# Attention phase: double-buffered key tile, with key and value projections moved to other head slots

A Trainium2 kernel in raw Bass, reviewed for correctness before it was run.

## The reference

~~~python
import numpy as np
import jax
import jax.numpy as jnp
def _softmax(x, axis=-1):
    return jax.nn.softmax(x, axis=axis)
def _gelu(x):
    return jax.nn.gelu(x, approximate=True)
def _silu(x):
    return jax.nn.silu(x)
def _sigmoid(x):
    return jax.nn.sigmoid(x)
def _layernorm(x, axis=-1, eps=1e-05):
    m = jnp.mean(x, axis=axis, keepdims=True)
    v = jnp.var(x, axis=axis, keepdims=True)
    return (x - m) / jnp.sqrt(v + eps)
def _scatter_add(tgt, idx, src, axis=0):
    return tgt.at[idx].add(src)
def _segment_sum(src, seg, n):
    return jax.ops.segment_sum(src, seg, n)
kernel_name = 'mk_prb_d1_jaxref_r4_da2450'
def setup_inputs(seed: int=0):
    np.random.seed(seed)
    _w = jnp.asarray
    def _L0_attn_setup():
        import jax, jax.numpy as jnp
        import numpy as np
        EMBED_DIM = 256
        NUM_HEADS = 16
        HEAD_DIM = EMBED_DIM // NUM_HEADS
        def _sinusoid_pos_emb(seq_len, dim):
            pos = jnp.arange(seq_len, dtype=jnp.float32)
            idx = jnp.arange(dim // 2, dtype=jnp.float32)
            inv_freq = 1.0 / 10000.0 ** (2.0 * idx / dim)
            ang = pos[:, None] * inv_freq[None, :]
            return jnp.concatenate([jnp.sin(ang), jnp.cos(ang)], axis=-1)
        def _relative_shift(x):
            b, h, s, _ = x.shape
            x = jnp.pad(x, ((0, 0), (0, 0), (0, 0), (1, 0)))
            x = x.reshape(b, h, s + 1, s)
            return x[:, :, 1:, :].reshape(b, h, s, s)
        key = jax.random.key(seed)
        ks = jax.random.split(key, 12)
        D = EMBED_DIM
        sc = 1.0 / np.sqrt(D)
        inp = {'x': jax.random.normal(ks[0], (2, 512, D), dtype=jnp.float32)}
        for i, name in enumerate(['Wq', 'Wk', 'Wv', 'Wp', 'Wo']):
            inp[name] = jax.random.normal(ks[1 + i], (D, D), dtype=jnp.float32) * sc
            inp['b' + name[1].lower()] = jnp.zeros((D,), dtype=jnp.float32)
        inp['u'] = jax.random.normal(ks[6], (1, NUM_HEADS, 1, HEAD_DIM), dtype=jnp.float32) * 0.05
        inp['v'] = jax.random.normal(ks[7], (1, NUM_HEADS, 1, HEAD_DIM), dtype=jnp.float32) * 0.05
        return inp
    _L0_attn_in = _L0_attn_setup()
    def _L0_ffn_setup():
        import jax, jax.numpy as jnp
        import numpy as np
        N, T, D = (4, 1024, 256)
        NUM_EXPERTS = 8
        EXPERT_CAP = 2.0
        MLP_RATIO = 4
        HIDDEN = MLP_RATIO * D
        key = jax.random.key(seed)
        k1, k2, k3, k4 = jax.random.split(key, 4)
        x = jax.random.normal(k1, (N, T, D), dtype=jnp.float32)
        gate_w = jax.random.truncated_normal(k2, -2.0, 2.0, (D, NUM_EXPERTS), dtype=jnp.float32) * 0.02
        w1 = jax.random.normal(k3, (NUM_EXPERTS, D, HIDDEN), dtype=jnp.float32) * 0.02
        w2 = jax.random.normal(k4, (NUM_EXPERTS, HIDDEN, D), dtype=jnp.float32) * 0.02
        return {'x': x, 'gate_w': gate_w, 'w1': w1, 'w2': w2}
    _L0_ffn_in = _L0_ffn_setup()
    _d = {'L0_attn_x': _L0_attn_in['x'], 'L0_attn_Wq': _L0_attn_in['Wq'], 'L0_attn_bq': _L0_attn_in['bq'], 'L0_attn_Wk': _L0_attn_in['Wk'], 'L0_attn_bk': _L0_attn_in['bk'], 'L0_attn_Wv': _L0_attn_in['Wv'], 'L0_attn_bv': _L0_attn_in['bv'], 'L0_attn_Wp': _L0_attn_in['Wp'], 'L0_attn_bp': _L0_attn_in['bp'], 'L0_attn_Wo': _L0_attn_in['Wo'], 'L0_attn_bo': _L0_attn_in['bo'], 'L0_attn_u': _L0_attn_in['u'], 'L0_attn_v': _L0_attn_in['v'], 'L0_ffn_gate_w': _L0_ffn_in['gate_w'], 'L0_ffn_w1': _L0_ffn_in['w1'], 'L0_ffn_w2': _L0_ffn_in['w2']}
    _x0 = _d['L0_attn_x']
    _d['L0_attn_x'] = jax.random.normal(jax.random.fold_in(jax.random.key(seed), 1), (32, 512, 256), dtype=_x0.dtype)
    del _x0
    return _d
def reference(L0_attn_x, L0_attn_Wq, L0_attn_bq, L0_attn_Wk, L0_attn_bk, L0_attn_Wv, L0_attn_bv, L0_attn_Wp, L0_attn_bp, L0_attn_Wo, L0_attn_bo, L0_attn_u, L0_attn_v, L0_ffn_gate_w, L0_ffn_w1, L0_ffn_w2):
    def _L0_attn_ref(x, Wq, bq, Wk, bk, Wv, bv, Wp, bp, Wo, bo, u, v):
        import jax, jax.numpy as jnp
        import numpy as np
        EMBED_DIM = 256
        NUM_HEADS = 16
        HEAD_DIM = EMBED_DIM // NUM_HEADS
        def _sinusoid_pos_emb(seq_len, dim):
            pos = jnp.arange(seq_len, dtype=jnp.float32)
            idx = jnp.arange(dim // 2, dtype=jnp.float32)
            inv_freq = 1.0 / 10000.0 ** (2.0 * idx / dim)
            ang = pos[:, None] * inv_freq[None, :]
            return jnp.concatenate([jnp.sin(ang), jnp.cos(ang)], axis=-1)
        def _relative_shift(x):
            b, h, s, _ = x.shape
            x = jnp.pad(x, ((0, 0), (0, 0), (0, 0), (1, 0)))
            x = x.reshape(b, h, s + 1, s)
            return x[:, :, 1:, :].reshape(b, h, s, s)
        B, S, D = x.shape
        H, P = (NUM_HEADS, HEAD_DIM)
        def heads(t):
            return t.reshape(B, S, H, P).transpose(0, 2, 1, 3)
        q = heads(x @ Wq + bq)
        k = heads(x @ Wk + bk)
        val = heads(x @ Wv + bv)
        pos = _sinusoid_pos_emb(S, D) @ Wp + bp
        pos = pos.reshape(S, H, P).transpose(1, 0, 2)
        content_score = jnp.einsum('bhsp,bhtp->bhst', q + u, k)
        pos_score = jnp.einsum('bhsp,htp->bhst', q + v, pos)
        pos_score = _relative_shift(pos_score)
        score = (content_score + pos_score) / jnp.sqrt(jnp.float32(P))
        weights = jax.nn.softmax(score, axis=-1)
        out = jnp.einsum('bhst,bhtp->bhsp', weights, val)
        out = out.transpose(0, 2, 1, 3).reshape(B, S, D)
        return out @ Wo + bo
    def _L0_ffn_ref(x, gate_w, w1, w2):
        import jax, jax.numpy as jnp
        import numpy as np
        N, T, D = (4, 1024, 256)
        NUM_EXPERTS = 8
        EXPERT_CAP = 2.0
        MLP_RATIO = 4
        HIDDEN = MLP_RATIO * D
        x = x.astype(jnp.float32)
        n, t, d = x.shape
        k = int(EXPERT_CAP * t / NUM_EXPERTS)
        scores = jnp.einsum('ntd,de->nte', x, gate_w)
        probs = jax.nn.softmax(scores, axis=-1)
        probs = jnp.transpose(probs, (0, 2, 1))
        g, m = jax.lax.top_k(probs, k)
        xin = jax.vmap(lambda xb, mb: xb[mb])(x, m)
        h = jax.nn.gelu(jnp.einsum('nekd,edf->nekf', xin, w1))
        h = jnp.einsum('nekf,efd->nekd', h, w2)
        weighted = g[..., None] * h
        flat_idx = (m + jnp.arange(n, dtype=m.dtype)[:, None, None] * t).reshape(-1)
        out = jnp.zeros((n * t, d), dtype=jnp.float32).at[flat_idx].add(weighted.reshape(-1, d))
        out = out.reshape(n, t, d)
        return out.astype(jnp.bfloat16)
    x = L0_attn_x
    xn = _layernorm(x, axis=-1)
    x = x + _L0_attn_ref(xn, L0_attn_Wq, L0_attn_bq, L0_attn_Wk, L0_attn_bk, L0_attn_Wv, L0_attn_bv, L0_attn_Wp, L0_attn_bp, L0_attn_Wo, L0_attn_bo, L0_attn_u, L0_attn_v) + _L0_ffn_ref(xn, L0_ffn_gate_w, L0_ffn_w1, L0_ffn_w2)
    return x
_drawn_inputs = setup_inputs
def setup_inputs(seed=0):
    import zlib
    import numpy as np
    out = dict(_drawn_inputs(seed))
    spreads = {'L0_attn_bq': (0.0, 0.747),
     'L0_attn_bk': (0.0, 0.8),
     'L0_attn_bv': (0.0, 0.1),
     'L0_attn_bp': (0.0, 0.8),
     'L0_attn_bo': (0.0, 0.1)}
    factors = {'L0_attn_u': 8.0, 'L0_attn_v': 8.0}
    for name, (base, spread) in spreads.items():
        noise = np.random.default_rng([zlib.crc32(name.encode()), seed]).standard_normal(out[name].shape)
        drawn = base * np.exp(spread * noise) if base else spread * noise
        out[name] = jnp.asarray(drawn.astype(out[name].dtype))
    for name, factor in factors.items():
        out[name] = (out[name] * factor).astype(out[name].dtype)
    return out
~~~

## The kernel before

This version passed the check below.

Parts that the change does not touch are left out, as marked.

~~~python
from contextlib import ExitStack
import numpy as np
import concourse.bass as bass
from concourse import mybir
ALU = mybir.AluOpType
ACT = mybir.ActivationFunctionType
F32 = mybir.dt.float32
F32R = mybir.dt.float32r
BF16 = mybir.dt.bfloat16
U32 = mybir.dt.uint32
AX_X = mybir.AxisListType.X
P = 128
D = 256
DC = D // P
B = 32
S = 512
TT = S // P
H = 16
HD = D // H
NQ = 4
QH = H // NQ
GH = 2
ROWS = P // GH
COPIES = ROWS // HD
MH = P // HD
NE = 8
F = 1024
FC = F // P
CAP = 2 * S // NE
HALF = B // 2
GB = 4
NG = B // GB
EPS = 1e-5
NEG = -3.0e38
FORMER = slice(0, P // 2)
LATER = slice(P // 2, P)
SPLITS = ((0, 0), (0, 1), (1, 0))
def wait(eng, sem, value):
    if isinstance(value, int) and value <= 0:
        return
    eng.wait_ge(sem, value)
def wait_alone(eng, sem, value):
# ... lines 43 to 54 left out
class Shared:
    def __init__(self, nc, ctx):
        def sb(name, words, dt=F32):
            return ctx.enter_context(nc.sbuf_tensor(name, [P, words], dt))
# ... lines 59 to 63 left out
        self.x_in = [ctx.enter_context(nc.semaphore(f"x_in{s}")) for s in range(2)]
        self.w1_in = ctx.enter_context(nc.semaphore("w1_in"))
        self.w2_in = ctx.enter_context(nc.semaphore("w2_in"))
    def weights(self):
        w1s = self.ring[:, 0:DC * F].rearrange("p (c f) -> p c f", c=DC)
        w2s = self.ring[:, DC * F:DC * F + FC * D].rearrange("p (c d) -> p c d", c=FC)
        return w1s, w2s
    def tokens(self):
        return self.gathered[:, :].rearrange("p (s k d) -> p s k d", s=2, k=GB)
def load_first(eng, w1, e, w1s):
    return eng.dma_start(w1s, w1[bass.ds(e, 1)].rearrange("o (c p) f -> p (o c) f", p=P))
def load_second(eng, w2, e, w2s):
    return eng.dma_start(w2s, w2[bass.ds(e, 1)].rearrange("o (c p) d -> p (o c) d", p=P))
def gather_tokens(pool, xn_d, picks, xg, e, g, k):
    return pool.indirect_dma_start(xg[:, g % 2, k], None, xn_d, bass.IndirectOffsetOnAxis(ap=picks[:, g * GB + k, e:e + 1], axis=0))
class Memory:
    def __init__(self, nc, ctx, phase):
        self.nc, self.ctx, self.phase = nc, ctx, phase
    def sb(self, name, shape, dt=F32):
        return self.ctx.enter_context(self.nc.sbuf_tensor(f"{self.phase}_{name}", shape, dt))
    def ps(self, name, shape):
        return self.ctx.enter_context(self.nc.psum_tensor(f"{self.phase}_{name}", shape, F32))
    def sem(self, name):
        return self.ctx.enter_context(self.nc.semaphore(f"{self.phase}_{name}"))
def shape_constants():
# ... lines 89 to 97 left out
    for head in range(QH):
        for kind in range(2):
            for copy in range(COPIES):
                column = head % GH * ROWS + copy * HD
                row = head * HD if picks_high[kind][copy] else P // 2 + head * HD
                spread[row:row + HD, kind, head // GH, column:column + HD] = np.eye(HD)
    return sinusoid, ident, first_row, spread
def attention_phase(nc, x, gate_w, w, w1, w2, consts, xn_d, xt_d, xs_d, att_d, sums_d, shared):
    sin_d, ident_d, first_row_d, spread_d = consts
    NS = 4
    PACK = P // 4
    EARLY = 3
    LEAD = 5
    LAG = 2
    NX = 8
    NW = 4
    BH = 2 * H
    QUADS = 2 * NQ
    GROUPS = BH // GH
    NG8 = H // GH
    TILES = BH // MH
    QUERIES, KEYS = 0, 1
    ITERS = B // 2
    with ExitStack() as ctx:
        m = Memory(nc, ctx, "att")
        ident, picks, chosen = shared.ident, shared.picks, shared.chosen
        w1s, w2s = shared.weights()
        xg = shared.tokens()
        spread = m.sb("spread", [P, 2, QH // GH, P], F32R)
        vectors = m.sb("vectors", [P, 5, DC])
        bias_q = m.sb("bias_q", [P, 2, DC])
        bv = m.sb("bv", [P, D])
        wqkv = m.sb("wqkv", [P, 2, 3, DC, D], F32R)
        pos = m.sb("pos", [P, NG8, S], F32R)
        shifted = m.sb("shifted", [P, NX, TT, S])
        wst = shifted[:, 1].rearrange("p t s -> p (t s)").rearrange("p (k c n) -> p k c n", k=4, c=DC)
        sinus = shifted[:, 0].rearrange("p t s -> p (t s)")[:, 0:DC * S].rearrange("p (c s) -> p c s", c=DC)
        flat = shifted[:, :, :, :].rearrange("p k t s -> p (k t s)")
        xin, xn, xts = (flat[:, k * NS * TT * D:(k + 1) * NS * TT * D] for k in range(1, 4))
        xin = xin.rearrange("p (n t d) -> p n t d", n=NS, t=TT)
        xn = xn.rearrange("p (n t d) -> p n t d", n=NS, t=TT)
        xts = xts.rearrange("p (n c s) -> p n c s", n=NS, c=DC)
        xt = m.sb("xt", [P, 2, 2, DC, S], F32R)
        xf = shared.gathered[:, 0:DC * S].rearrange("p (c s) -> p c s", c=DC)
        qn = m.sb("qn", [P, 2, S])
        qc = m.sb("qc", [P, 2, 2, S], F32R)
        kc = m.sb("kc", [P, 2, S], F32R)
        qu = m.sb("qu", [P, 2, S], F32R)
        qv = m.sb("qv", [P, 2, S], F32R)
        kd = m.sb("kd", [P, 2, S], F32R)
        val = m.sb("val", [P, 2, TT, H, HD + 1])
        xo = shared.ring[:, :].rearrange("p (k t c) -> p k t c", k=NW, t=TT)
        mn = m.sb("mn", [P, NX, TT])
        pt = m.sb("pt", [P, TT, S])
        osb = m.sb("osb", [P, 2, QH, P])
        rows = shared.gathered[:, DC * S:(DC + 2) * S].rearrange("p (h s) -> p h s", h=2)
        best = m.sb("best", [P, 2, CAP])
        first_row = m.sb("first_row", [P, 2])
        scores_t = pt[:, 0:2]
        probs = pt[:, 2:4].rearrange("p h (t r) -> p h t r", t=TT)
        small = osb[:, :, :, :].rearrange("p k h t -> p (k h t)")
        top, den, inv = (small[:, k * P:(k + 1) * P] for k in range(3))
        gw = small[:, 3 * P:3 * P + DC * (2 * PACK - NE)].rearrange("p (c n) -> p c n", c=DC)
        stats = small[:, 4 * P:4 * P + NS * TT * 6].rearrange("p (n t k) -> p n t k", n=NS, t=TT)
        mv = small[:, 5 * P:5 * P + NS * TT * 2].rearrange("p (n t k) -> p n t k", n=NS, t=TT)
        sd = small[:, 6 * P:6 * P + NS * TT].rearrange("p (n t) -> p n t", n=NS)
        rstd = small[:, 6 * P + NS * TT:6 * P + 2 * NS * TT].rearrange("p (n t) -> p n t", n=NS)
        eps = small[:, 7 * P:7 * P + 1]
        where = chosen[:, :].bitcast(U32).rearrange("p (h r) -> p h r", h=2)
        token = picks[:, :].bitcast(F32).rearrange("p (h r) -> p h r", h=2)
        quad = m.ps("quad", [P, 2, 2, S])
# ... lines 169 to 172 left out
        p3 = probs.rearrange("p h t (b e) -> p (h t b) e", e=NE)
        qn_k = qn[:, 1]
        op = m.ps("op", [P, S])
        mp = m.ps("mp", [P, S])
        bias_k, bias_p = vectors[:, 1], vectors[:, 2]
        gate_in = m.sem("gate_in")
# ... lines 179 to 223 left out
        qu_low = m.sem("qu_low")
        k_high = m.sem("k_high")
        k_low = m.sem("k_low")
        v_full = m.sem("v_full")
        v_ready = m.sem("v_ready")
# ... lines 229 to 231 left out
        qu_out = m.sem("qu_out")
        kd_full = m.sem("kd_full")
        kd_out = m.sem("kd_out")
        x_full = m.sem("x_full")
        x_out = m.sem("x_out")
        x_written = [m.sem(f"x_written{k}") for k in range(NX)]
        x_shifted = [m.sem(f"x_shifted{k}") for k in range(NX)]
        s_full = m.sem("s_full")
        added = m.sem("added")
        exp_done = m.sem("exp_done")
        t_full = m.sem("t_full")
        t_out_dve = m.sem("t_out_dve")
        t_out_act = m.sem("t_out_act")
        o_full = m.sem("o_full")
        o_out = m.sem("o_out")
        o_stored = [m.sem(f"o_stored{k}") for k in range(2)]
        def even_group(kk, last):
            g = kk // GH + 1
            return g if kk % GH == 0 and not (last and g >= GROUPS) else None
        def odd_group(kk, last):
            g = (kk + 7) // GH
            return g if kk % GH == 1 and not (last and g >= GROUPS) else None
        def query_tile(kk, last):
            t = (kk + 3) // MH + 1
            return t if kk % MH == 5 and not (last and t >= TILES) else None
        def key_tile(kk, last):
            t = (kk - 3) // MH + 1
            return t if kk % MH == 3 and not (last and t >= TILES) else None
        def values_at(kk, last):
            half = {9: 0, H - 1: 1}.get(kk % H)
            return (kk // H + 1, half) if half is not None and not (last and kk // H + 1 >= 2) else None
        def picks_at(i, kk):
            n = i * BH + kk if isinstance(i, int) and i < EARLY else 0
            return range(5 * (n - 1) // 4, 5 * n // 4) if n else ()
        def lists_at(i, kk):
            return isinstance(i, int) and i == EARLY - 1 and kk == H + 1
        def of_slot(kk):
            return kk % NX, kk // NX
        def of_head(kk):
            j = kk % GH
            return slice(j * ROWS, (j + 1) * ROWS)
        with nc.Block() as block:
            @block.sync
            def _(sp):
                def load_x(b):
                    sp.dma_start(xin[:, b % NS], x[b].rearrange("(p t) d -> p t d", t=TT)).then_inc(x_in[b % NS], 16)
                def store_xn(b):
                    sp.wait_ge(normed, b + 1)
                    sp.dma_start(xn_d[b * S:(b + 1) * S].rearrange("(p t) d -> p t d", t=TT), xn[:, b % NS]).then_inc(xn_stored[b % NS], 16)
                def store_xt(b):
                    sp.wait_ge(copied, b + 1)
                    sp.dma_start(xt_d[b], xts[:, b % NS]).then_inc(xt_stored[b % NS], 16)
                def load_xt(b):
                    wait_alone(sp, xt_low, b)
# ... lines 286 to 352 left out
            def _(pool):
# ... lines 354 to 357 left out
                def in_order(tile):
                    return tile.rearrange("p (q t) -> p t q", t=TT)
                def by_tile(tile):
                    return tile.rearrange("p (t q) -> p t q", t=TT)
                def split_queries(v, k, spread_full, high, low):
                    wait_alone(pool, spread_full, v * (MH // GH))
                    pool.tensor_copy(by_tile(qc[:, k, 0]), in_order(qn[:, k])).then_inc(high, 1)
                    wait_alone(pool, high, v * 3 + 1)
                    pool.tensor_tensor(by_tile(qc[LATER, k, 1]), in_order(qn[LATER, k]), by_tile(qc[LATER, k, 0].bitcast(F32)),
                                       ALU.subtract).then_inc(high, 1)
                    wait_alone(pool, high, v * 3 + 2)
                    pool.tensor_tensor(by_tile(qc[LATER, k, 0]), in_order(qn[FORMER, k]), by_tile(qc[FORMER, k, 0].bitcast(F32)),
                                       ALU.subtract).then_inc(low, 1)
                    wait_alone(pool, low, v + 1)
                    pool.tensor_copy(by_tile(qc[FORMER, k, 1]), in_order(qn[LATER, k])).then_inc(high, 1)
                    wait_alone(pool, high, v * 3 + 3)
                def with_v(i, t):
                    v = i * TILES + t
                    wait_alone(pool, q_kept, v * 2 + 2)
                    split_queries(v, 1, qv_full, qv_high, qv_low)
                def with_u(i, t):
                    v = i * TILES + t
                    wait_alone(pool, q_kept, v * 2 + 2)
                    split_queries(v, 0, qu_full, qu_high, qu_low)
                def keys(i, t):
                    v = i * TILES + t
                    wait_alone(pool, k_kept, v + 1)
                    wait_alone(pool, kd_full, v * (MH // GH))
                    pool.tensor_copy(kc[:, 0], qn_k).then_inc(k_high, 1)
                    wait_alone(pool, k_high, v * 3 + 1)
                    pool.tensor_tensor(kc[LATER, 1], qn_k[LATER], kc[LATER, 0].bitcast(F32), ALU.subtract).then_inc(k_high, 1)
                    wait_alone(pool, k_high, v * 3 + 2)
                    pool.tensor_tensor(kc[LATER, 0], qn_k[FORMER], kc[FORMER, 0].bitcast(F32), ALU.subtract).then_inc(k_low, 1)
                    wait_alone(pool, k_low, v + 1)
                    pool.tensor_copy(kc[FORMER, 1], qn_k[LATER]).then_inc(k_high, 1)
                    wait_alone(pool, k_high, v * 3 + 3)
                def split_xt(b, s):
                    wait_alone(pool, xt_in, (b + 1) * 16)
                    wait_alone(pool, q_full, (b - 1) * (H // MH))
                    wait_alone(pool, k_full, (b - 1) * (H // MH))
                    wait_alone(pool, v_full, (b - 1) * 2)
                    pool.tensor_copy(xt[:, s, 0], xf[:, :, :]).then_inc(xt_high, 1)
                    wait_alone(pool, xt_high, b + 1)
                    pool.tensor_tensor(xt[:, s, 1], xf[:, :, :], xt[:, s, 0].bitcast(F32), ALU.subtract).then_inc(xt_low, 1)
                def read_x(i, kk):
                    slot, turn = of_slot(kk)
                    wait_alone(pool, x_written[slot], (i * (BH // NX) + turn + 1) * 16)
                    wait_alone(pool, t_full, (i * BH + kk - NX + 1) * TT)
                    pool.dma_start(shifted[:, slot], xs_d[slot][S:S + S * S].rearrange("(p t c) -> p t c", t=TT, c=S)).then_inc(x_shifted[slot], 16)
                split_xt(0, 0)
                pool.wait_ge(p_out_dve, NG8 // 2)
                pool.wait_ge(p_out_act, NG8 // 2)
                with_v(0, 0)
                keys(0, 0)
                with_u(0, 0)
                pool.wait_ge(p_low, DC * 2)
                pool.wait_ge(w_low, 1)
                read_x(0, 0)
                for n in range(NS):
                    pool.wait_ge(xn_stored[n], 16 * (B // NS))
                    pool.wait_ge(xt_stored[n], 16 * (B // NS))
                read_x(0, 1)
                read_x(0, 2)
                with_v(0, 1)
                split_xt(1, 1)
                def body(i):
                    last = isinstance(i, int) and i == ITERS - 1
                    for kk in range(BH):
                        t = kk // MH + 1
                        if not (last and kk + LEAD - 2 >= BH):
                            read_x(i, kk + LEAD - 2)
                        if kk % MH == 4 and not (last and t >= TILES):
                            keys(i, t)
                        if kk % MH == 5 and not (last and t >= TILES):
                            with_u(i, t)
                        if kk % MH == 6 and t % 2 and not last:
                            split_xt(i * 2 + 2 + t // 2, t // 2)
                        if kk % MH == MH - 1 and not (last and t + 1 >= TILES):
                            with_v(i, t + 1)
                ends_apart(pool, ITERS, body)
                pool.wait_ge(picked, 2)
                pool.wait_ge(xt_low, B)
                for n in range(NS):
                    pool.wait_ge(xn_stored[n], 16 * (B // NS))
                by_batch = picks[:, :].rearrange("p (b e) -> p b e", e=NE)
                for g in range(2):
                    for k in range(GB):
                        gather_tokens(pool, xn_d, by_batch, xg, 0, g, k).then_inc(shared.x_in[g], 16)
            @block.scalar
            def _(act):
                act.wait_ge(eps_set, 1)
                def find_root(b):
                    act.wait_ge(aggr, (b + 1) * TT)
                    act.activation(sd[:, b % NS], mv[:, b % NS, :, 1], ACT.Sqrt, bias=eps).then_inc(root, 1)
                def copy_turned(b):
                    act.wait_ge(turned, b + 1)
# ... lines 454 to 457 left out
                def keep_positions(c):
                    act.wait_ge(p_full, c + 1)
                    act.activation(qc[:, c, 0], (mp, op)[c][:, :], ACT.Identity, bias=bias_p[:, c:c + 1]).then_inc(p_high, 1)
                    act.activation(qc[FORMER, c, 1], (mp, op)[c][LATER, :], ACT.Identity, bias=bias_p[LATER, c:c + 1]).then_inc(p_high, 1)
                def keep_queries(i, t):
                    v = i * TILES + t
                    act.wait_ge(q_full, v + 1)
                    wait(act, qu_high, v * 3)
                    wait(act, qu_low, v)
                    wait(act, qv_high, v * 3)
                    wait(act, qv_low, v)
                    wait(act, k_high, v * 3)
                    wait(act, k_low, v)
                    for k in range(2):
                        act.activation(qn[:, k], mp[:, :], ACT.Identity, bias=bias_q[:, k, t % DC:t % DC + 1]).then_inc(q_kept, 1)
                def keep_keys(i, t):
                    v = i * TILES + t
                    act.wait_ge(k_full, v + 1)
                    act.wait_ge(qv_low, v + 1)
                    act.wait_ge(qv_high, v * 3 + 3)
                    act.activation(qn_k, mp[:, :], ACT.Identity, bias=bias_k[:, t % DC:t % DC + 1]).then_inc(k_kept, 1)
                for b in range(B):
                    find_root(b)
# ... lines 481 to 497 left out
                copy_turned(B - 1)
                def x_evacuate(i, kk, half):
                    if half == 0 and not (isinstance(i, int) and i * BH + kk < NW):
                        slot, turn = of_slot(kk - NW)
                        act.wait_ge(x_written[slot], (i * (BH // NX) + turn + 1) * 16)
                    act.wait_ge(x_full, (i * BH + kk) * 2 + half + 1)
                    act.activation(xo[:, kk % NW, 2 * half:2 * half + 2, 1:S + 1], xp[:, :, :], ACT.Copy).then_inc(x_out, 1)
                def exponential(i, kk, t):
                    act.wait_ge(added, (i * BH + kk) * TT + t + 1)
# ... lines 507 to 563 left out
            def _(dve):
# ... lines 565 to 583 left out
                def position_lows(c):
                    dve.wait_ge(p_high, c * 2 + 1)
                    dve.scalar_tensor_tensor(qc[LATER, c, 1], (mp, op)[c][LATER, :], bias_p[LATER, c:c + 1], qc[LATER, c, 0].bitcast(F32), ALU.add,
                                             ALU.subtract).then_inc(p_low, 1)
                    dve.wait_ge(p_low, c * 2 + 1)
                    dve.scalar_tensor_tensor(qc[LATER, c, 0], (mp, op)[c][FORMER, :], bias_p[FORMER, c:c + 1], qc[FORMER, c, 0].bitcast(F32), ALU.add,
                                             ALU.subtract).then_inc(p_low, 1)
                def qv_evacuate(i, g):
                    v = i * GROUPS + g
                    dve.wait_ge(qv_full, v + 1)
                    wait(dve, x_full, (v - 1) * GH * 2)
                    dve.tensor_copy(qv[:, g % 2], mp[:, :]).then_inc(qv_out, 1)
                def qu_evacuate(i, g):
                    v = i * GROUPS + g
                    dve.wait_ge(qu_full, v + 1)
                    wait(dve, s_full, (v - 1) * GH * TT)
                    dve.tensor_copy(qu[:, g % 2], mp[:, :]).then_inc(qu_out, 1)
                def kd_evacuate(i, g):
                    v = i * GROUPS + g
                    dve.wait_ge(kd_full, v + 1)
                    wait(dve, s_full, (v - 1) * GH * TT)
                    dve.tensor_copy(kd[:, g % 2], mp[:, :]).then_inc(kd_out, 1)
                def stage_v(i, bb, half):
                    b = i * 2 + bb
                    dve.wait_ge(v_full, b * 2 + half + 1)
                    wait(dve, o_full, (b - 1) * H)
                    dve.tensor_tensor(val[:, bb % 2, 2 * half:2 * half + 2, :, 0:HD],
# ... lines 611 to 645 left out
                def keep_lists():
                    dve.wait_ge(back, 1)
                    dve.tensor_copy(picks[:, :], mp[:, 0:2 * P]).then_inc(picked, 1)
                    dve.tensor_copy(chosen[:, :], mp[:, 2 * P:4 * P]).then_inc(picked, 1)
                statistics(0)
                for b in range(B):
# ... lines 652 to 660 left out
                    if b == 6:
                        dve.wait_ge(w_high, 1)
                        dve.tensor_tensor(wqkv[:, 1], wst[:, 0:3], wqkv[:, 0].bitcast(F32), ALU.subtract).then_inc(w_low, 1)
                    if 7 <= b < 7 + NG8 // 2:
                        g = 2 * (b - 7)
                        dve.wait_ge(p_spread, g + 1)
                        dve.tensor_copy(pos[:, g], mp[:, :]).then_inc(p_out_dve, 1)
                    if b == 16:
                        dve.wait_ge(ones_set, 2)
# ... lines 670 to 682 left out
                over_experts = [P, B * TT, NE]
                dve.tensor_tensor(p3, g3, top.unsqueeze(2).to_broadcast(over_experts), ALU.subtract).then_inc(step, 1)
                qu_evacuate(0, 0)
                dve.wait_ge(exped, 1)
# ... lines 687 to 695 left out
                def body(i):
                    first = isinstance(i, int) and i == 0
                    last = isinstance(i, int) and i == ITERS - 1
                    for kk in range(BH):
# ... lines 700 to 704 left out
                        if turning:
                            t_evacuate(i, kk - LAG, 0)
                            t_evacuate(i, kk - LAG, 1)
                        if even is not None:
                            kd_evacuate(i, even)
                        if odd is not None:
                            qv_evacuate(i, odd)
                        add(i, kk, 3)
                        if not (last and kk == BH - 1):
                            add(i, kk + 1, 0)
                        if turning:
                            t_evacuate(i, kk - LAG, 2)
                        if even is not None:
                            qu_evacuate(i, even)
                        if values:
# ... lines 720 to 722 left out
                        for n in picks_at(i, kk):
                            if n < 6 * (CAP // 8):
                                pick(n)
                            elif n == 6 * (CAP // 8):
                                list_tokens()
                for i in range(EARLY):
# ... lines 729 to 736 left out
            def _(pe):
# ... lines 738 to 752 left out
                def project_positions(c):
                    for k in range(DC):
                        ins = pe.matmul((mp, op)[c][:, :], wst[:, 3, k, c * P:(c + 1) * P], sinus[:, k, :], start=(k == 0), stop=(k == DC - 1))
                    ins.then_inc(p_full, 1)
                def spread_out(bank, kind, g, stacked):
                    half = g % (MH // GH) // (QH // GH)
                    return pe.matmul(bank, spread[:, kind, g % (QH // GH), :], stacked[:, half], start=True, stop=True)
                def spread_positions(g):
                    if g % 2:
                        wait(pe, p_out_act, g // 2)
                    else:
                        wait(pe, p_out_dve, g // 2)
                    c = g * GH // MH
                    spread_out((mp, op)[g % 2][:, :], KEYS, g, qc[:, c]).then_inc(p_spread, 1)
                def project(k, t, sem):
                    s = t // DC % 2
                    for n, (wi, xi) in enumerate(SPLITS):
                        for c in range(DC):
                            ins = pe.matmul(mp[:, :], wqkv[:, wi, k, c, t % DC * P:(t % DC + 1) * P], xt[:, s, xi, c, :],
                                            start=(n == 0 and c == 0), stop=(n == 2 and c == DC - 1))
                    ins.then_inc(sem, 1)
# ... lines 774 to 776 left out
                def project_k(i, t):
                    project(1, t, k_full)
                def project_v(i, bb, half):
                    s = bb % 2
                    for t in range(2):
                        tok = (2 * half + t) * P
                        for n, (wi, xi) in enumerate(SPLITS):
                            for c in range(DC):
                                ins = pe.matmul(mp[:, t * D:(t + 1) * D], xt[:, s, xi, c, tok:tok + P], wqkv[:, wi, 2, c, :],
                                                start=(n == 0 and c == 0), stop=(n == 2 and c == DC - 1))
                    ins.then_inc(v_full, 1)
                def spread_qv(i, g):
                    v = i * TILES + g // (MH // GH)
                    pe.wait_ge(qv_low, v + 1)
                    pe.wait_ge(qv_high, v * 3 + 3)
                    spread_out(mp[:, :], QUERIES, g, qc[:, 1]).then_inc(qv_full, 1)
                def spread_qu(i, g):
                    v = i * TILES + g // (MH // GH)
                    pe.wait_ge(qu_low, v + 1)
                    pe.wait_ge(qu_high, v * 3 + 3)
                    spread_out(mp[:, :], QUERIES, g, qc[:, 0]).then_inc(qu_full, 1)
                def spread_kd(i, g):
                    t = g // (MH // GH)
                    pe.wait_ge(k_low, i * TILES + t + 1)
                    pe.wait_ge(k_high, (i * TILES + t) * 3 + 3)
                    spread_out(mp[:, :], KEYS, g, kc).then_inc(kd_full, 1)
                def odd_done(i, kk, last):
                    v_done = i * 4 + 2 + 2 * ((kk + 1) // H) + (1 if (kk + 1) % H > 9 else 0)
                    if kk % MH == 5 and query_tile(kk, last) is not None:
                        pe.wait_ge(q_kept, (i * TILES + query_tile(kk, last) + 1) * 2)
                    elif kk % MH == 3 and key_tile(kk, last) is not None:
                        pe.wait_ge(k_kept, i * TILES + key_tile(kk, last) + 1)
                    elif values_at(kk, last):
                        pe.wait_ge(v_ready, v_done)
                    elif lists_at(i, kk):
                        pe.wait_ge(picked, 2)
                    elif odd_group(kk, last) is not None:
                        pe.wait_ge(qv_out, i * GROUPS + odd_group(kk, last) + 1)
                def position(i, kk, t):
                    n = i * BH + kk
                    if t == 0:
                        pe.wait_ge(qv_out, i * GROUPS + kk // GH + 1)
                    if t % 2 == 0:
                        wait(pe, x_out, n * 2 + t // 2)
                    rows = of_head(kk)
                    ins = pe.matmul(xp[:, t % 2, :], qv[rows, kk // GH % 2, t * P:(t + 1) * P], pos[rows, kk // GH % NG8, :], start=True, stop=True)
                    if t % 2:
                        ins.then_inc(x_full, 1)
                def content(i, kk, t):
                    n = i * BH + kk
                    if t == 0:
                        pe.wait_ge(qu_out, i * GROUPS + kk // GH + 1)
                        pe.wait_ge(kd_out, i * GROUPS + kk // GH + 1)
                    wait(pe, added, n * TT + t - 1)
                    rows = of_head(kk)
                    pe.matmul(sp_[:, t % 2, :], qu[rows, kk // GH % 2, t * P:(t + 1) * P], kd[rows, kk // GH % 2, :],
                              start=True, stop=True).then_inc(s_full, 1)
                def scores(i, kk, half, last):
                    for t in (2 * half, 2 * half + 1):
                        ck, ct = (kk, t + 1) if t < TT - 1 else (kk + 1, 0)
                        if not (last and ck >= BH):
                            content(i, ck, ct)
                        if not (last and kk + LEAD >= BH):
                            position(i, kk + LEAD, t)
                def turn(i, kk, c):
                    n = i * BH + kk
                    pe.wait_ge(exp_done, (n + 1) * TT)
                    if c == 1:
                        wait(pe, t_out_act, n)
                    else:
                        wait(pe, t_out_dve, n * (TT - 1) + max(c - 1, 0))
                    for t in range(TT):
                        ins = pe.transpose(tp[:, c % 2, t * P:(t + 1) * P], shifted[:, kk % NX, t, c * P:(c + 1) * P], ident[:, :])
                    ins.then_inc(t_full, 1)
                def times_values(i, kk):
# ... lines 852 to 855 left out
                    for c in range(TT):
                        if c < TT - 1:
                            pe.wait_ge(t_out_dve, n * (TT - 1) + c + 1)
                        else:
                            pe.wait_ge(t_out_act, n + 1)
                        for t in range(TT):
# ... lines 862 to 985 left out
CONST_LOADS = 3 + 4 + 5 + 1
def ffn_phase(nc, x, Wo, bo, w1, w2, xn_d, shared, ffn_d, att_d, sums_d, inv_d, mid_d, out):
    MIX = 1
    with ExitStack() as ctx:
# ... lines 990 to 1063 left out
        with nc.Block() as block:
# ... lines 1065 to 1173 left out
            def _(act):
                def split_w1(e, f):
# ... lines 1176 to 1178 left out
                    act.activation(w1p[:, 0, :, cols], w1s[:, :, cols], ACT.Copy).then_inc(w1_high, 1)
                def split_w2(e, half):
                    wait(act, (y_half, y_full)[half], e * NG * GB)
                    act.wait_ge(w2_in, (e + 1) * 16)
                    rows = slice(half * FC // 2, (half + 1) * FC // 2)
# ... lines 1184 to 1221 left out
            def _(dve):
                def split_x(e, g):
                    t = e * NG + g
                    dve.wait_ge(x_high, t + 1)
                    dve.tensor_tensor(xp[:, g % 2, 1], tx[:, :, :], xp[:, g % 2, 0].bitcast(F32), ALU.subtract).then_inc(x_low, 1)
                def y_evacuate(e, g, k):
                    t = e * NG + g
# ... lines 1229 to 1233 left out
                def split_w1(e, f):
                    dve.wait_ge(w1_high, e * FC + f + 1)
                    cols = slice(f * P, (f + 1) * P)
                    dve.tensor_tensor(w1p[:, 1, :, cols], w1s[:, :, cols], w1p[:, 0, :, cols].bitcast(F32), ALU.subtract).then_inc(w1_low, 1)
                def split_w2(e, half):
                    dve.wait_ge(w2_high, e * 2 + half + 1)
                    rows = slice(half * FC // 2, (half + 1) * FC // 2)
                    dve.tensor_tensor(w2p[:, 1, rows], w2s[:, rows, :], w2p[:, 0, rows].bitcast(F32), ALU.subtract).then_inc(w2_low, 1)
                def mid_evacuate(b, s):
                    dve.wait_ge(biased, b + 1)
                    dve.wait_ge(a_full, b + 1)
                    wait(dve, m_stored[s], (b // 2) * 16 if isinstance(b, int) else (b - s) * 8)
                    dve.tensor_tensor(mid[:, s], ap, xi[:, s], ALU.add).then_inc(m_out, 1)
                def add_sum(g, k):
# ... lines 1248 to 1251 left out
                def body(e, mixing=False):
                    first = isinstance(e, int) and e == 0
                    last = isinstance(e, int) and e == NE - 1
                    for g in range(NG):
                        t = e * NG + g
                        for f in range(FC):
                            dve.wait_ge(h_full, t * FC + f + 1)
                            dve.tensor_tensor(hp[:, g % 2, 1, f], hf[:, f % 2], hp[:, g % 2, 0, f].bitcast(F32),
                                              ALU.subtract).then_inc(h_low, 1)
                            if f == 2 and not (last and g == NG - 1):
                                split_x(e, g + 1)
# ... lines 1263 to 1285 left out
            def _(pe):
                def down(e, g, k, half):
                    t = e * NG + g
                    if half == 0:
# ... lines 1290 to 1292 left out
                    if k == 0:
                        pe.wait_ge(w2_low, e * 2 + half + (1 if g >= 0 else -1))
                    for f in range(4 * half, 4 * half + 4):
                        for s, (hi, wi) in enumerate(SPLITS):
                            ins = pe.matmul(yp[:, k % 2, 0:D], hp[:, g % 2, hi, f, k * CAP:(k + 1) * CAP], w2p[:, wi, f, :],
                                            start=(f == 0 and s == 0), stop=(f == FC - 1 and s == 2))
                    ins.then_inc((y_half, y_full)[half], 1)
                def times_wo(e, g, b):
                    pe.wait_ge(divided, b + 1)
# ... lines 1302 to 1344 left out
def build(nc, x, Wq, bq, Wk, bk, Wv, bv, Wp, bp, Wo, bo, u, v, gate_w, w1, w2, out):
    names = ("sinusoid", "ident", "first_row", "spread")
    c = {n: nc.inline_tensor(a, name=f"const_{n}").ap() for n, a in zip(names, shape_constants())}
    xn_d = nc.dram_tensor("xn_d", [B * S, D], F32).ap()
    xt_d = nc.dram_tensor("xt_d", [B, P, DC, S], F32).ap()
    ffn_d = nc.dram_tensor("ffn_d", [B * S, D], F32).ap()
    xs_d = nc.dram_tensor("xs_d", [S * P + 8 * S * (S + 1)], F32).ap()[S * P:].rearrange("(k n) -> k n", k=8)
    att_d = nc.dram_tensor("att_d", [B, D, S], F32).ap()
    sums_d = nc.dram_tensor("sums_d", [B, H, S], F32).ap()
    inv_d = nc.dram_tensor("inv_d", [B, H, S], F32).ap()
    mid_d = nc.dram_tensor("mid_d", [B, S, D], F32).ap()
# ... lines 1356 to 1362 left out
_INS = ["L0_attn_x", "L0_attn_Wq", "L0_attn_bq", "L0_attn_Wk", "L0_attn_bk", "L0_attn_Wv", "L0_attn_bv", "L0_attn_Wp",
        "L0_attn_bp", "L0_attn_Wo", "L0_attn_bo", "L0_attn_u", "L0_attn_v", "L0_ffn_gate_w", "L0_ffn_w1", "L0_ffn_w2"]
_OUTS = [((B, S, D), "float32")]
def kernel(**inputs):
# ... lines 1367 to 1372 left out
    for name in _INS:
        a = _np.ascontiguousarray(inputs[name])
        arrays[f"in_{name}_dram"] = a
        args.append(nc.dram_tensor(f"in_{name}_dram", a.shape, _mybir.dt.from_np(a.dtype), kind="ExternalInput").ap())
    for i, (shape, dtype) in enumerate(_OUTS):
        dt = _mybir.dt.from_np(_np.dtype(dtype))
        args.append(nc.dram_tensor(f"out_{i}_dram", shape, dt, kind="ExternalOutput").ap())
# ... lines 1380 to 1384 left out
~~~

## The change

The change gives the split key tile `kc` two buffers. The Pool engine can then split the next key tile while the TensorE is still spreading the current one. Key projections move two heads earlier, from `kk % MH == 3` to `kk % MH == 1`, and the Pool split moves from 4 to 2. The first value half moves from head 9 to head 11, so that the shared `mp` bank still has one extra user per odd head.

~~~diff
--- before.py
+++ after.py
@@ -140,9 +140,9 @@
         xt = m.sb("xt", [P, 2, 2, DC, S], F32R)
         xf = shared.gathered[:, 0:DC * S].rearrange("p (c s) -> p c s", c=DC)
         qn = m.sb("qn", [P, 2, S])
         qc = m.sb("qc", [P, 2, 2, S], F32R)
-        kc = m.sb("kc", [P, 2, S], F32R)
+        kc = m.sb("kc", [P, 2, 2, S], F32R)
         qu = m.sb("qu", [P, 2, S], F32R)
         qv = m.sb("qv", [P, 2, S], F32R)
         kd = m.sb("kd", [P, 2, S], F32R)
         val = m.sb("val", [P, 2, TT, H, HD + 1])
@@ -254,12 +254,12 @@
         def query_tile(kk, last):
             t = (kk + 3) // MH + 1
             return t if kk % MH == 5 and not (last and t >= TILES) else None
         def key_tile(kk, last):
-            t = (kk - 3) // MH + 1
-            return t if kk % MH == 3 and not (last and t >= TILES) else None
+            t = (kk - 1) // MH + 1
+            return t if kk % MH == 1 and not (last and t >= TILES) else None
         def values_at(kk, last):
-            half = {9: 0, H - 1: 1}.get(kk % H)
+            half = {11: 0, H - 1: 1}.get(kk % H)
             return (kk // H + 1, half) if half is not None and not (last and kk // H + 1 >= 2) else None
         def picks_at(i, kk):
             n = i * BH + kk if isinstance(i, int) and i < EARLY else 0
             return range(5 * (n - 1) // 4, 5 * n // 4) if n else ()
@@ -381,16 +381,17 @@
                     split_queries(v, 0, qu_full, qu_high, qu_low)
                 def keys(i, t):
                     v = i * TILES + t
                     wait_alone(pool, k_kept, v + 1)
-                    wait_alone(pool, kd_full, v * (MH // GH))
-                    pool.tensor_copy(kc[:, 0], qn_k).then_inc(k_high, 1)
+                    wait_alone(pool, kd_full, (v - 1) * (MH // GH))
+                    both = kc[:, t % 2]
+                    pool.tensor_copy(both[:, 0], qn_k).then_inc(k_high, 1)
                     wait_alone(pool, k_high, v * 3 + 1)
-                    pool.tensor_tensor(kc[LATER, 1], qn_k[LATER], kc[LATER, 0].bitcast(F32), ALU.subtract).then_inc(k_high, 1)
+                    pool.tensor_tensor(both[LATER, 1], qn_k[LATER], both[LATER, 0].bitcast(F32), ALU.subtract).then_inc(k_high, 1)
                     wait_alone(pool, k_high, v * 3 + 2)
-                    pool.tensor_tensor(kc[LATER, 0], qn_k[FORMER], kc[FORMER, 0].bitcast(F32), ALU.subtract).then_inc(k_low, 1)
+                    pool.tensor_tensor(both[LATER, 0], qn_k[FORMER], both[FORMER, 0].bitcast(F32), ALU.subtract).then_inc(k_low, 1)
                     wait_alone(pool, k_low, v + 1)
-                    pool.tensor_copy(kc[FORMER, 1], qn_k[LATER]).then_inc(k_high, 1)
+                    pool.tensor_copy(both[FORMER, 1], qn_k[LATER]).then_inc(k_high, 1)
                     wait_alone(pool, k_high, v * 3 + 3)
                 def split_xt(b, s):
                     wait_alone(pool, xt_in, (b + 1) * 16)
                     wait_alone(pool, q_full, (b - 1) * (H // MH))
@@ -425,9 +426,9 @@
                     for kk in range(BH):
                         t = kk // MH + 1
                         if not (last and kk + LEAD - 2 >= BH):
                             read_x(i, kk + LEAD - 2)
-                        if kk % MH == 4 and not (last and t >= TILES):
+                        if kk % MH == 2 and not (last and t >= TILES):
                             keys(i, t)
                         if kk % MH == 5 and not (last and t >= TILES):
                             with_u(i, t)
                         if kk % MH == 6 and t % 2 and not last:
@@ -798,14 +799,14 @@
                 def spread_kd(i, g):
                     t = g // (MH // GH)
                     pe.wait_ge(k_low, i * TILES + t + 1)
                     pe.wait_ge(k_high, (i * TILES + t) * 3 + 3)
-                    spread_out(mp[:, :], KEYS, g, kc).then_inc(kd_full, 1)
+                    spread_out(mp[:, :], KEYS, g, kc[:, t % 2]).then_inc(kd_full, 1)
                 def odd_done(i, kk, last):
-                    v_done = i * 4 + 2 + 2 * ((kk + 1) // H) + (1 if (kk + 1) % H > 9 else 0)
+                    v_done = i * 4 + 2 + 2 * ((kk + 1) // H) + (1 if (kk + 1) % H > 11 else 0)
                     if kk % MH == 5 and query_tile(kk, last) is not None:
                         pe.wait_ge(q_kept, (i * TILES + query_tile(kk, last) + 1) * 2)
-                    elif kk % MH == 3 and key_tile(kk, last) is not None:
+                    elif kk % MH == 1 and key_tile(kk, last) is not None:
                         pe.wait_ge(k_kept, i * TILES + key_tile(kk, last) + 1)
                     elif values_at(kk, last):
                         pe.wait_ge(v_ready, v_done)
                     elif lists_at(i, kk):
~~~

## The check

The check is the build for the chip, then a run in the instruction-level simulator with its race detector on. The run must end, and the outputs must be finite and agree with the reference within bounds. The ways it can end:

A. it passes
B. a data race: two accesses to the same memory (SBUF, PSUM or DRAM) that nothing orders, a PSUM bank conflict among them
C. a semaphore race: a wait that different increments can meet, or an increment or clear that is not ordered with a wait and can change what the wait sees
D. deadlock or hang: instructions wait on each other for ever, whether the build finds the cycle, the simulator stops, or the run times out
E. NaN or inf turns up in an output or on the way
F. wrong values: finite, but they differ from the reference by more than the check allows
G. a read of memory that was never written or still holds another tile's data, or an access out of bounds
H. the build refuses the kernel: no space, an operand or instruction that the hardware rules do not allow, or a check of the builder such as low-precision accumulation
I. the chip stops the program with an error

## The review, before the run

**Key buffer, safe.** Tile `v` goes to `kc[:, t % 2]`. The buffer's previous user is tile `v-2`, whose four spreads are all counted at `(v - 1) * (MH // GH)`, the new `kd_full` wait.
- With `TILES = 4`, `t = 4` and the next trip's `t = 0` both select buffer 0.
- `spread_kd` derives `t = g // 4` and uses the same parity.
- Its `k_low` and `k_high` counts still match one and three increments per tile.
- Consecutive Pool splits keep their `wait_alone` between stages, which the Trainium skill's GPSIMD page requires across cores.

**`qn[:, 1]`, safe.** `with_v(t)` runs at `kk % 8 == 7`, and `keep_keys` waits `qv_low` and `qv_high` at `v*3+3`. `keep_queries` for the next tile waits `k_high` and `k_low`. Keys at 2 come before the query tile at 5.

**`xt` slots, safe.**
- Batch `2i` needs key tile 1, now at head 1, before `split_xt` at head 6.
- Batch `2i+1` needs key tile 3 at head 17 and values at 11 and 15, before the split at 22.
- The `split_xt` waits are counts and stay valid.

**Values, safe.** In `odd_done`, `> 11` gives `v_done` = 3, 4, 5, 6 (plus `4i`) at heads 11, 15, 27, 31. Each equals the halves staged by then.

**Space.** `kc` grows by 4 KiB per partition. Adding the visible tensors and the inferred shared ones gives about 212,200 bytes. The Trainium skill's SBUF page leaves about 208 KiB (212,992 bytes) usable, so it is tight but fits.

**`mp` bank, the doubtful place.** Every odd head gives `mp` to `spread_qv` and then to at most one more user. Before the change these extra users were:
- keys at 3, 11, 19, 27;
- queries at 5, 13, 21, 29;
- values at 9, 15, 25, 31;
- the expert lists at `lists_at`: `i == EARLY - 1 and kk == H + 1`, trip 2, head 17.

Head 17 was free: 17 % 8 is 1 and 17 % 16 is not 9.

After the change, `key_tile(17, False)` returns `(17 - 1) // 8 + 1 = 3`, so keys occupy 1, 9, 17, 25. The values were moved out of 9 and 25, but `lists_at` still names 17. In trip 2, head 17 therefore has two claimants for `mp`.

`odd_done` shows the loss directly. Its `elif key_tile(...)` branch is taken first, so PE waits `k_kept` and never reaches `pe.wait_ge(picked, 2)`. The only other visible `picked` wait is Pool's after the loop.

`keep_lists` still reads all of `mp`: `mp[:, 0:2 * P]` into `picks` and `mp[:, 2 * P:4 * P]` into `chosen`. `keep_keys` reads all of `mp` on ScalarE.

The PE loop body is hidden, which leaves two outcomes.
- **Independent `if`s:** both sets of PE writes go into `mp` in one head. If the projection is first, the list transposes overwrite `mp` with nothing waiting for `keep_keys`' read. If the lists are first, the projection overwrites `mp` with nothing waiting for DVE's copies. Either is an unordered PE write against another engine's read of one bank. The Trainium skill's PSUM page says hardware does not arbitrate this, and the race detector should report it.
- **One `elif` chain like `odd_done`:** one claimant is dropped. Either `back` never rises and DVE stops in `keep_lists`, or `k_full` lacks an increment and ScalarE stops in `keep_keys`. That is a hang.

The Pool and DVE bodies use independent `if`s for their per-head steps, which favours the first reading. Passing would need an incidental ordering through `x_out` or `added` that covers both readers.

Least trust: `lists_at` at head 17 of trip 2, together with the branch order in `odd_done`. Heads 3, 7, 19 and 23 are now free. The lists could move to head 19 (`H + 3`).

Chances: A 6%, B 49%, C 2%, D 34%, E 1%, F 4%, G 1%, H 3%, I 0%.

Forecast: B

## The result

The version failed with a data race.

~~~text
PsumBankConflict: PSUM bank conflict (core 0): Activation READ(att_mp) and the earlier PE WRITE(att_mp) both use PSUM bank 7, partitions 0-31, and nothing orders them: the earlier instruction is PE instruction #3990 and engine Activation is only synchronized with PE instructions through #3986. Two engines may not access one 2048-byte PSUM bank within the same 32-partition quadrant at the same time, reads included and whether or not their bytes overlap (here partitions 0-127 on PE and 0-127 on Activation): the bank is one single-ported RAM per partition and the hardware does not arbitrate. On trn2 the NEFF runs to completion and NRT reports TRAINIUM_NC_ERROR_TYPE_PSUM_COLLISION (NRT_EXEC_COMPLETED_WITH_ERR, code 1004), a colliding read can return corrupted data and a colliding Activation or DVE write is mostly dropped; measured for every pairing of a PE write, an Activation read or write and a DVE read or write in one block, clean across quadrants and across banks. Order the two with a semaphore wait, or put them on different banks. (neuron-cc's scheduler fences such pairs, in a pass concourse does not run; Tile serializes the accesses to each PSUM bank.)
Prior Instruction I-16328 :  PE Matmult out=[dt.float32@att_mp_set+384:[[512, 128], [1, 128]]] in=[dt.float32@ident_set:[[128, 128], [1, 128]], dt.float32@att_best_set+128:[[256, 128], [1, 128]]] start_tensor_calc=True stop_tensor_calc=True is_transpose=True tile_size=(128, 128) tile_position=(0, 0)  update:S[att_back]++1
Current Instruction I-3940 : ACT Activation wait:S[att_qv_high]>=R[Activation_tmp_3937] out=[dt.float32@att_qn_set+512:[[1024, 128], [1, 512]]] in=[dt.float32@att_mp_set:[[512, 128], [1, 512]], dt.float32@att_vectors_set+3:[[10, 128], [1, 1]], 1, 0] func=ActivationFunctionType.Identity  update:S[att_k_kept]++1
~~~

## The repair

A later version passed the same check. Against the failing version:

~~~diff
--- before.py
+++ after.py
@@ -258,19 +258,19 @@
             t = (kk - 1) // MH + 1
             return t if kk % MH == 1 and not (last and t >= TILES) else None
         def values_at(kk, last):
             half = {11: 0, H - 1: 1}.get(kk % H)
             return (kk // H + 1, half) if half is not None and not (last and kk // H + 1 >= 2) else None
         def picks_at(i, kk):
             n = i * BH + kk if isinstance(i, int) and i < EARLY else 0
             return range(5 * (n - 1) // 4, 5 * n // 4) if n else ()
         def lists_at(i, kk):
-            return isinstance(i, int) and i == EARLY - 1 and kk == H + 1
+            return isinstance(i, int) and i == EARLY - 1 and kk == H + 3
         def of_slot(kk):
             return kk % NX, kk // NX
         def of_head(kk):
             j = kk % GH
             return slice(j * ROWS, (j + 1) * ROWS)
         with nc.Block() as block:
             @block.sync
             def _(sp):
                 def load_x(b):
~~~

## Why

The fault is two users of the PSUM bank `mp` in one head, with nothing ordering the second's write against the first's read.

**How they came to share a head.** After the change, `key_tile` tests `kk % MH == 1`, so key projections fall on heads 1, 9, 17 and 25. The values were moved off heads 9 and 25 (`{11: 0, H - 1: 1}`) to make room. `lists_at` was left at `kk == H + 1`, which is head 17, and is true only at `i == EARLY - 1`, trip 2. Before the change head 17 had no other extra user, because keys were at 3, 11, 19 and 27. Now `key_tile(17, False)` returns `(17 - 1) // 8 + 1 = 3`, so key tile 3 and the expert lists both use `mp` there.

**Matching the message to the code.**
- The prior instruction is a PE transpose of `att_best` into `att_mp_set+384`, and it increments `att_back`. `keep_lists` waits on `back` and reads `mp[:, 2 * P:4 * P]`, so this is a list transpose into the last quarter of the bank.
- The current instruction is the activation in `keep_keys`: it writes `qn_k` (`att_qn_set+512`), increments `k_kept` and reads all 512 columns of `mp`. Its bias is at `att_vectors_set+3`. `bias_k` is `vectors[:, 1]`, which starts at word 2, so `t % DC` is 1, which fits `t = 3`.

**Order of events.**
1. PE projects key tile 3 into `mp` and increments `k_full`.
2. PE goes on to the list transposes without waiting for `k_kept`.
3. ScalarE reads `mp`. It has waited on `k_full`, which covers the projection but nothing later.

The message says ScalarE is synchronized with PE only through #3986, while the transpose is #3990. Four transposes, one per 128-column quarter, would be #3987 to #3990. The PE body is left out, so that count is an inference.

`odd_done` shows the same collision. At head 17 its `elif key_tile(...)` branch is taken, so PE waits there for `k_kept` and never reaches `pe.wait_ge(picked, 2)`. That wait on `k_kept` comes too late to hold back the transposes. The skipped `picked` wait may also leave `keep_lists`' copies unprotected from PE's next write to `mp`. The run stopped before showing that.

**The repair.** Its one changed line moves the lists to `H + 3`, head 19. There 19 % 8 is 3, which is neither a key head (1) nor a query head (5), and 19 % 16 is neither 11 nor 15. `mp` has one extra user again. In `odd_done` the first three branches fail, and `pe.wait_ge(picked, 2)` is reached. Each extra user now reaches its own wait in `odd_done`, so this cures the order rather than silencing the checker.

The lists are still made in time. `list_tokens` belongs to n = 96, which `picks_at` yields when `i * BH + kk` is 78: trip 2, head 14, before head 17 or 19.

The second `kc` buffer, its `(v - 1)` wait, the Pool split at head 2 and the values at head 11 are unchanged in the passing version. They are not the fault.

## On a chip

Yes, it can do harm. The tool's message says the hardware does not arbitrate such a pair: when the accesses overlap, a collision error is raised and the read can return wrong data. By the code, if the transposes land before ScalarE's read, key tile 3 of that trip would be taken from transposed lists instead of keys; which of these occurs depends on timing, and no chip run is shown.

## The review in hindsight

The review was right. The deciding step was to list every extra user of `mp` by head before and after the change, and to evaluate `key_tile(17, False)` against the unchanged `lists_at`. It then read the branch order in `odd_done` and saw that `pe.wait_ge(picked, 2)` is never reached there.

Its first ordering is the one the tool printed: "If the projection is first, the list transposes overwrite `mp` with nothing waiting for `keep_keys`' read." The move it offered, `H + 3`, is the repair.

It left 34% on a hang because the PE loop body is left out and an `elif` chain there would have dropped one user. The independent `if`s in the Pool and DVE bodies were fair evidence for the race. No real flaw shows.

## What to carry to other kernels

When work is moved to another slot of a hand-made schedule, list every user of the shared bank by slot, before and after, including users that appear in only one trip. A one-off such as `lists_at` is easy to leave behind when the periodic users move around it. Where the waits sit in an `if`/`elif` chain, check that no two conditions whose waits are both still needed can hold at once, because the second one's wait is then silently skipped. A semaphore wait does not cover instructions that come after the one that increments it; a later write to the same PSUM bank and quadrants needs its own order against the reader.
